# A change to a kernel

A Trainium2 kernel in Tile for eight cores. Each change is traced through the code before it is run; then its result is given, and at the end why.

## The inputs

From the reference program:

~~~python
kernel_name = 'mk_adaln_d2_jaxref_r8_fe2360'
~~~

The reference program's inputs, by name, type and shape, before any split over the cores:

~~~text
L0_attn_x: bfloat16 [8, 512, 128]
L0_attn_w_qkv: bfloat16 [384, 128]
L0_attn_w_proj: bfloat16 [128, 128]
L0_attn_b_proj: bfloat16 [128]
L0_ffn_gamma: bfloat16 [128]
L0_ffn_beta: bfloat16 [128]
L0_ffn_Wg: bfloat16 [8, 128]
L0_ffn_W1: bfloat16 [8, 128, 512]
L0_ffn_b1: bfloat16 [8, 512]
L0_ffn_W2: bfloat16 [8, 512, 128]
L0_ffn_b2: bfloat16 [8, 128]
L0_c: bfloat16 [8, 128]
L0_wmod: bfloat16 [128, 768]
L1_attn_Wq: bfloat16 [128, 128]
L1_attn_bq: bfloat16 [128]
L1_attn_Wk: bfloat16 [128, 128]
L1_attn_bk: bfloat16 [128]
L1_attn_Wv: bfloat16 [128, 1024]
L1_attn_bv: bfloat16 [1024]
L1_attn_gamma: bfloat16 [128]
L1_attn_beta: bfloat16 [128]
L1_ffn_gate_w: bfloat16 [8, 128]
L1_ffn_expert_w: bfloat16 [8, 128, 128]
L1_c: bfloat16 [8, 128]
L1_wmod: bfloat16 [128, 768]
~~~

## The kernel

This version passes the check below.

~~~python
import contextlib
import concourse.tile as tile
from concourse import mybir
import concourse.bass as bass
F32 = mybir.dt.float32
BF = mybir.dt.bfloat16
U32 = mybir.dt.uint32
I32 = mybir.dt.int32
A = mybir.AluOpType
AF = mybir.ActivationFunctionType
ET = mybir.EngineType
X = mybir.AxisListType.X
R8 = ("core_a", "core_b", "hbm")
NoSync = mybir.DependencyInfo(mybir.DependencyClass.NoSync, mybir.DependencyReason.DATA)
def input_shard_spec():
    return {
        "L0_attn_x": (R8, None, None),
        "L0_c": (R8, None),
        "L1_c": (R8, None),
    }
def kernel(tc, ins, outs):
    nc = tc.nc
    V, S, G, T, Y = nc.vector, nc.scalar, nc.gpsimd, nc.tensor, nc.sync
    with contextlib.ExitStack() as st:
        sp = st.enter_context(tc.sbuf_pool(name="sb", bufs=1))
        def sb(shape, dt, name):
            return sp.tile(shape, dt, name=name)
        def after(first, then):
            tc.add_manual_dep(then.ins, first.ins.name, NoSync, reason="order")
        S.preload_act_table_set("natural_log_exp_and_others")
        xt = sb([128, 4, 128], BF, "xt")
        cc_ = sb([128, 2], BF, "cc_")
        wmod = sb([128, 2, 768], BF, "wmod")
        wqkv = sb([128, 3, 128], BF, "wqkv")
        wpr = sb([128, 128], BF, "wpr")
        W1 = sb([128, 8, 512], BF, "W1")
        W2 = sb([128, 8, 4, 128], BF, "W2")
        rows = sb([8, 2, 128], BF, "rows")
        b1r = sb([1, 4096], BF, "b1r")
        b2r = sb([8, 128], BF, "b2r")
        colb = sb([128, 6], BF, "colb")
        bvc = sb([128, 8], BF, "bvc")
        wq = sb([128, 3, 128], BF, "wq")
        wv = sb([128, 1024], BF, "wv")
        ew = sb([128, 8, 128], BF, "ew")
        def col(i, n):
            G.dma_start(out=colb[:, i:i + 1], in_=ins[n].rearrange("(d a) -> d a", a=1))
        Y.dma_start(out=cc_[:, 0:1], in_=ins["L0_c"].rearrange("a d -> d a"))
        S.dma_start(out=xt[:], in_=ins["L0_attn_x"][0].rearrange("(c p) d -> p c d", p=128))
        Y.dma_start(out=wmod[:, 0, :], in_=ins["L0_wmod"][:, :])
        Y.dma_start(out=wqkv[:], in_=ins["L0_attn_w_qkv"].rearrange("(j p) d -> p j d", p=128))
        S.dma_start(out=wpr[:], in_=ins["L0_attn_w_proj"][:, :])
        Y.dma_start(out=b1r[:], in_=ins["L0_ffn_b1"].rearrange("(a e) f -> a (e f)", a=1))
        S.dma_start(out=W1[:, 0:4], in_=ins["L0_ffn_W1"][0:4].rearrange("e d f -> d e f"))
        Y.dma_start(out=rows[:, 0, :], in_=ins["L0_ffn_Wg"][:, :])
        Y.dma_start(out=b2r[:], in_=ins["L0_ffn_b2"][:, :])
        S.dma_start(out=W1[:, 4:8], in_=ins["L0_ffn_W1"][4:8].rearrange("e d f -> d e f"))
        Y.dma_start(out=cc_[:, 1:2], in_=ins["L1_c"].rearrange("a d -> d a"))
        Y.dma_start(out=wmod[:, 1, :], in_=ins["L1_wmod"][:, :])
        Y.dma_start(out=W2[:, 0:4], in_=ins["L0_ffn_W2"][0:4].rearrange("e (k p) d -> p e k d", p=128))
        Y.dma_start(out=wv[:], in_=ins["L1_attn_Wv"][:, :])
        Y.dma_start(out=W2[:, 4:8], in_=ins["L0_ffn_W2"][4:8].rearrange("e (k p) d -> p e k d", p=128))
        Y.dma_start(out=wq[:, 0, :], in_=ins["L1_attn_Wq"][:, :])
        Y.dma_start(out=wq[:, 1, :], in_=ins["L1_attn_Wk"][:, :])
        Y.dma_start(out=ew[:], in_=ins["L1_ffn_expert_w"].rearrange("e f h -> f e h"))
        Y.dma_start(out=rows[:, 1, :], in_=ins["L1_ffn_gate_w"][:, :])
        ident = sb([128, 128], BF, "ident")
        V.memset(ident[:], 0.0)
        G.affine_select(out=ident[:], in_=ident[:], pattern=[[-1, 128]], compare_op=A.not_equal, fill=1.0, base=0, channel_multiplier=1)
        for i, n in enumerate(["L0_ffn_gamma", "L0_ffn_beta"]):
            col(i, n)
        mask = sb([128, 128], BF, "mask")
        V.memset(mask[:], 1.0)
        mk3 = mask[:].rearrange("p (b e) -> p b e", e=8)
        G.affine_select(out=mk3, in_=mk3, pattern=[[-8, 16], [0, 8]], compare_op=A.is_ge, fill=0.0, base=0, channel_multiplier=1)
        G.affine_select(out=mk3, in_=mk3, pattern=[[8, 16], [0, 8]], compare_op=A.is_ge, fill=0.0, base=7, channel_multiplier=-1)
        col(4, "L0_attn_b_proj")
        e127 = sb([128, 1], F32, "e127")
        V.memset(e127[:], 0.0)
        G.affine_select(out=e127[:], in_=e127[:], pattern=[[0, 1]], compare_op=A.not_equal, fill=1.0, base=-127, channel_multiplier=1)
        eps = sb([128, 2], F32, "eps")
        V.memset(eps[:, 0:1], 1e-5)
        V.memset(eps[:, 1:2], 1e-6)
        mhalf = sb([128, 2], F32, "mhalf")
        V.memset(mhalf[:], -0.5)
        L127 = sb([128, 128], BF, "L127")
        V.memset(L127[:], 0.0)
        V.memset(L127[:, 127:128], 1.0)
        onesb = sb([128, 128], BF, "onesb")
        V.memset(onesb[:], 1.0)
        iota8 = sb([128, 8], U32, "iota8")
        G.iota(iota8[:], pattern=[[1, 8]], base=0, channel_multiplier=0)
        ph = st.enter_context(contextlib.ExitStack())
        pp = ph.enter_context(tc.psum_pool(name="ps", bufs=1))
        def psb(dt=F32):
            return pp.tile([128, 512], dt, name="b1", tag="b1", bufs=2)
        silh = sb([128, 2, 2], BF, "silh")
        mod = [sb([128, 6], F32, "mod%d" % l) for l in range(2)]
        modp = [sb([128, 2], F32, "modp%d" % l) for l in range(2)]
        gg = [sb([128, 2], F32, "gg%d" % l) for l in range(2)]
        rbb = [sb([128, 2, 128], F32, "rbb%d" % l) for l in range(2)]
        rbg = [sb([128, 128], F32, "rbg%d" % l) for l in range(2)]
        def mod_layer(l):
            sc = sb([128, 2], F32, "sc%d" % l)
            V.tensor_scalar_max(sc[:, 0:1], cc_[:, l:l + 1], -80.0)
            S.activation(out=sc[:, 1:2], in_=sc[:, 0:1], func=AF.Exp, scale=-1.0)
            sd = sb([128, 2], F32, "sd%d" % l)
            V.tensor_scalar_add(sd[:, 0:1], sc[:, 1:2], 1.0)
            V.reciprocal(out=sd[:, 1:2], in_=sd[:, 0:1])
            sil = sb([128, 1], F32, "sil%d" % l)
            V.tensor_tensor(out=sil[:], in0=sd[:, 1:2], in1=cc_[:, l:l + 1], op=A.mult)
            V.tensor_copy(out=silh[:, l, 0:1], in_=sil[:])
            V.tensor_tensor(out=silh[:, l, 1:2], in0=sil[:], in1=silh[:, l, 0:1], op=A.subtract)
            mp = pp.tile([128, 6, 2], F32, name="mp", tag="b1", bufs=2)
            for j in range(6):
                T.matmul(mp[:, j, :], lhsT=wmod[:, l, j * 128:(j + 1) * 128], rhs=silh[:, l, :], start=True, stop=True)
            V.tensor_reduce(out=mod[l][:], in_=mp[:], axis=X, op=A.add)
            V.tensor_scalar_add(modp[l][:], mod[l][:, 1::3], 1.0)
            sg = sb([128, 2], F32, "sg%d" % l)
            V.tensor_scalar(out=sg[:], in0=mod[l][:, 2::3], scalar1=0.0, scalar2=2.0, op0=A.is_ge, op1=A.mult)
            mg = sb([128, 2], F32, "mg%d" % l)
            V.scalar_tensor_tensor(out=mg[:], in0=mod[l][:, 2::3], scalar=-1.0, in1=mod[l][:, 2::3], op0=A.mult, op1=A.max)
            V.tensor_scalar_max(mg[:], mg[:], 0.25)
            V.scalar_tensor_tensor(out=gg[l][:], in0=sg[:], scalar=-1.0, in1=mg[:], op0=A.add, op1=A.mult)
        def mod_rows(l):
            mb = sb([128, 3], BF, "mb%d" % l)
            c0 = 4 - 3 * l
            V.tensor_copy(out=mb[:, 0:1], in_=mod[l][:, c0:c0 + 1])
            V.tensor_copy(out=mb[:, 1:2], in_=mod[l][:, c0 - 1:c0])
            V.tensor_copy(out=mb[:, 2:3], in_=gg[l][:, 1 - l:2 - l])
            pr = psb()
            for i in range(3):
                T.matmul(pr[:, i * 128:(i + 1) * 128], lhsT=mb[:, i:i + 1].to_broadcast([128, 128]), rhs=ident[:], start=True, stop=True)
            V.tensor_scalar_add(rbb[l][:, 0, :], pr[:, 0:128], 1.0)
            S.copy(out=rbb[l][:, 1, :], in_=pr[:, 128:256])
            S.copy(out=rbg[l][:], in_=pr[:, 256:384])
        def stats(src, cs, nm):
            n = len(cs)
            s6 = sb([128, n, 6], F32, nm + "s")
            mv = sb([128, n, 2], F32, nm + "m")
            for i, c in enumerate(cs):
                V.bn_stats(out=s6[:, i, :], in_=src(c))
            for i, c in enumerate(cs):
                V.bn_aggr(out=mv[:, i, :], in_=s6[:, i, :])
            return mv
        def rstd(mv, n, nm, pool=False):
            r = sb([128, n], F32, nm + "r")
            v = sb([128, n], F32, nm + "v")
            if pool:
                G.tensor_scalar(out=v[:], in0=mv[:, :, 1], scalar1=1e-5, scalar2=None, op0=A.add)
                G.tensor_tensor(out=r[:], in0=v[:], in1=mhalf[:, 0:n], op=A.pow)
            else:
                S.activation(out=v[:], in_=mv[:, :, 1], func=AF.Ln, bias=eps[:, 0:1])
                S.activation(out=r[:], in_=v[:], func=AF.Exp, scale=-0.5)
            return r
        mod_layer(0)
        mv = stats(lambda c: xt[:, c, :], range(4), "l0")
        r = rstd(mv, 4, "l0")
        xh = sb([128, 4, 128], BF, "xh")
        for c in range(4):
            mv_last = V.tensor_scalar(out=xh[:, c, :], in0=xt[:, c, :], scalar1=mv[:, c, 0:1], scalar2=r[:, c:c + 1], op0=A.subtract, op1=A.mult)
        wT = sb([128, 3, 128], BF, "wT")
        pw = psb(BF)
        for j in range(3):
            T.transpose(out=pw[:, j * 128:(j + 1) * 128], in_=wqkv[:, j, :], identity=ident[:])
        V.tensor_copy(out=wT[:].rearrange("p a b -> p (a b)"), in_=pw[:, 0:384])
        hT = sb([128, 512], BF, "hT")
        pt = psb(BF)
        for c in range(4):
            T.transpose(out=pt[:, c * 128:(c + 1) * 128], in_=xh[:, c, :], identity=ident[:])
        V.tensor_scalar(out=hT[:], in0=pt[:], scalar1=modp[0][:, 0:1], scalar2=mod[0][:, 0:1], op0=A.mult, op1=A.add)
        def elu1(ps, name):
            e = sb([128, 512], BF, name + "e")
            S.activation(out=e[:], in_=ps[:], func=AF.Relu, scale=-1.0)
            e2 = sb([128, 512], BF, name + "e2")
            S.activation(out=e2[:], in_=e[:], func=AF.Exp, scale=-1.0)
            q = sb([128, 512], BF, name + "r")
            V.tensor_scalar_max(q[:], ps[:], 0.0)
            o = sb([128, 512], BF, name)
            V.tensor_tensor(out=o[:], in0=q[:], in1=e2[:], op=A.add)
            return o
        pk = pp.tile([128, 1024], F32, name="pk", tag="up", bufs=2)
        for c in range(4):
            T.matmul(pk[:, c * 128:(c + 1) * 128], lhsT=hT[:, c * 128:(c + 1) * 128], rhs=wT[:, 1, :], start=True, stop=True)
        for c in range(4):
            T.matmul(pk[:, 512 + c * 128:512 + (c + 1) * 128], lhsT=hT[:, c * 128:(c + 1) * 128], rhs=wT[:, 2, :], start=True, stop=True)
        pq = pp.tile([128, 1024], F32, name="pq", tag="up", bufs=2)
        T.matmul(pq[:, 0:512], lhsT=wT[:, 0, :], rhs=hT[:], start=True, stop=True)
        kf = elu1(pk[:, 0:512], "kf")
        va = sb([128, 4, 129], BF, "va")
        V.memset(va[:, :, 128:129], 1.0)
        S.copy(out=va[:, :, 0:128], in_=pk[:, 512:1024].rearrange("p (c d) -> p c d", c=4))
        pkv = psb()
        for c in range(4):
            T.matmul(pkv[:, 0:129], lhsT=kf[:, c * 128:(c + 1) * 128], rhs=va[:, c, :], start=(c == 0), stop=(c == 3))
        qf = elu1(pq[:, 0:512], "qf")
        kvs = sb([128, 2, 128], BF, "kvs")
        ks = sb([128, 1], F32, "ks")
        V.tensor_copy(out=ks[:], in_=pkv[:, 128:129])
        V.tensor_scalar(out=kvs[:, 1, :], in0=mask[:], scalar1=ks[:], scalar2=None, op0=A.mult)
        V.tensor_tensor(out=kvs[:, 0, :], in0=pkv[:, 0:128], in1=mask[:], op=A.mult)
        mod_rows(0)
        wps = sb([128, 128], BF, "wps")
        V.tensor_scalar(out=wps[:], in0=wpr[:], scalar1=gg[0][:, 0:1], scalar2=None, op0=A.mult)
        pwp = psb(BF)
        T.transpose(out=pwp[:, 0:128], in_=wps[:], identity=ident[:])
        wpT = sb([128, 128], BF, "wpT")
        S.copy(out=wpT[:], in_=pwp[:, 0:128])
        bpd = sb([128, 128], BF, "bpd")
        bpc = sb([128, 1], F32, "bpc")
        V.tensor_tensor(out=bpc[:], in0=gg[0][:, 0:1], in1=colb[:, 4:5], op=A.mult)
        V.tensor_scalar(out=bpd[:], in0=ident[:], scalar1=bpc[:], scalar2=None, op0=A.mult)
        pnd = pp.tile([128, 1024], F32, name="pnd", tag="up", bufs=2)
        x1 = sb([128, 4, 128], F32, "x1")
        z1 = sb([128, 512], F32, "z1")
        z = sb([128, 512], F32, "z")
        oT = sb([128, 512], BF, "oT")
        T.matmul(pnd[:, 512:1024], lhsT=kvs[:, 1, :], rhs=qf[:], start=True, stop=True)
        T.matmul(pnd[:, 0:512], lhsT=kvs[:, 0, :], rhs=qf[:], start=True, stop=True)
        for hf in range(2):
            sl = slice(hf * 256, hf * 256 + 256)
            S.activation(out=z1[:, sl], in_=pnd[:, 512 + hf * 256:768 + hf * 256], func=AF.Ln, bias=eps[:, 1:2])
            S.activation(out=z[:, sl], in_=z1[:, sl], func=AF.Exp, scale=-1.0)
            V.tensor_tensor(out=oT[:, sl], in0=pnd[:, sl], in1=z[:, sl], op=A.mult)
            px = psb()
            for i in range(2):
                c = 2 * hf + i
                T.matmul(px[:, i * 128:(i + 1) * 128], lhsT=onesb[:], rhs=bpd[:], start=True, stop=False)
                T.matmul(px[:, i * 128:(i + 1) * 128], lhsT=oT[:, c * 128:(c + 1) * 128], rhs=wpT[:], start=False, stop=True)
            V.tensor_tensor(out=x1[:, 2 * hf:2 * hf + 2, :], in0=px[:, 0:256].rearrange("p (c d) -> p c d", c=2), in1=xt[:, 2 * hf:2 * hf + 2, :], op=A.add)
        M0_first = []
        def fold_matrix(i, nm):
            gc = sb([128, 2], F32, nm + "g")
            first = V.tensor_copy(out=gc[:, 0:1], in_=colb[:, i:i + 1])
            V.tensor_tensor(out=gc[:, 1:2], in0=gc[:, 0:1], in1=e127[:], op=A.mult)
            m = sb([128, 128], BF, nm)
            V.tensor_scalar(out=m[:], in0=ident[:], scalar1=gc[:, 0:1], scalar2=gc[:, 1:2], op0=A.mult, op1=A.subtract)
            V.tensor_copy(out=m[:, 127:128], in_=colb[:, i + 1:i + 2])
            M0_first.append(first)
            return m
        M0 = fold_matrix(0, "M0")
        after(mv_last, M0_first[0])
        W1f = sb([128, 8, 512], BF, "W1f")
        for e in range(8):
            p = pp.tile([128, 512], F32, name="pf", tag="y", bufs=2)
            T.matmul(p[:], lhsT=M0[:], rhs=W1[:, e, :], start=True, stop=False)
            T.matmul(p[:], lhsT=L127[0:1, :], rhs=b1r[:, e * 512:(e + 1) * 512], start=False, stop=True)
            S.copy(out=W1f[:, e, :], in_=p[:])
        def adaln(xv, l, cs, nm, h, n, pool):
            k = len(cs)
            mv = stats(xv, cs, nm + "a")
            r = rstd(mv, k, nm + "a", pool)
            t1 = sb([128, k, 128], F32, nm + "t")
            for i, c in enumerate(cs):
                V.scalar_tensor_tensor(out=t1[:, i, :], in0=xv(c), scalar=mv[:, i, 0:1], in1=rbb[l][:, 0, :], op0=A.subtract, op1=A.mult)
            for i, c in enumerate(cs):
                V.scalar_tensor_tensor(out=h[:, c, :], in0=t1[:, i, :], scalar=r[:, i:i + 1], in1=rbb[l][:, 1, :], op0=A.mult, op1=A.add)
            mv = stats(lambda c: h[:, c, :], cs, nm + "b")
            r = rstd(mv, k, nm + "b", pool)
            for i, c in enumerate(cs):
                V.tensor_scalar(out=n[:, c, 0:127], in0=h[:, c, 0:127], scalar1=mv[:, i, 0:1], scalar2=r[:, i:i + 1], op0=A.subtract, op1=A.mult)
        def toT(dst, src, cs):
            p = psb(BF)
            for i, c in enumerate(cs):
                T.transpose(out=p[:, i * 128:(i + 1) * 128], in_=src[:, c, :], identity=ident[:])
            V.tensor_copy(out=dst[:, cs[0] * 128:(cs[-1] + 1) * 128], in_=p[:, 0:128 * len(cs)])
        n0 = sb([128, 4, 128], BF, "n0")
        V.memset(n0[:, :, 127:128], 1.0)
        n1 = sb([128, 4, 128], BF, "n1")
        V.memset(n1[:, :, 127:128], 1.0)
        h0 = sb([128, 4, 128], F32, "h0")
        h1 = sb([128, 4, 128], F32, "h1")
        xnT = sb([128, 512], BF, "xnT")
        nT = sb([128, 512], BF, "nT")
        def gate_T(i, dst, m=None):
            p = psb(BF)
            T.transpose(out=p[:, 0:8], in_=rows[:, i, :], identity=ident[0:8, 0:8])
            if m is None:
                V.tensor_copy(out=dst[:], in_=p[:, 0:8])
                return
            t = sb([128, 8], BF, "gateT%d" % i)
            V.tensor_copy(out=t[:], in_=p[:, 0:8])
            p2 = psb()
            T.matmul(p2[:, 0:8], lhsT=m[:], rhs=t[:], start=True, stop=True)
            V.tensor_copy(out=dst[:], in_=p2[:, 0:8])
        x1v = lambda c: x1[:, c, :]
        adaln(x1v, 0, (0, 1), "f0", h0, n0, False)
        toT(xnT, n0, (0, 1))
        adaln(x1v, 0, (2, 3), "f1", h0, n0, False)
        toT(xnT, n0, (2, 3))
        WgT = sb([128, 8], BF, "WgT")
        gate_T(0, WgT, M0)
        pl = pp.tile([128, 4, 8], F32, name="pl", tag="b1", bufs=2)
        for c in range(4):
            T.matmul(pl[:, c, :], lhsT=xnT[:, c * 128:(c + 1) * 128], rhs=WgT[:], start=True, stop=True)
        lg = sb([128, 4, 8], F32, "lg")
        V.tensor_copy(out=lg[:], in_=pl[:])
        m8 = sb([128, 4, 8], F32, "m8")
        i8 = sb([128, 4, 8], U32, "i8")
        for c in range(4):
            V.max(out=m8[:, c, :], in_=lg[:, c, :])
        m8d = sb([128, 4, 8], F32, "m8d")
        V.tensor_tensor(out=m8d[:], in0=m8[:], in1=m8[:, :, 0:1].to_broadcast([128, 4, 8]), op=A.subtract)
        th = sb([128, 4, 8], F32, "th")
        S.activation(out=th[:], in_=m8d[:], func=AF.Tanh, scale=0.5)
        for c in range(4):
            V.max_index(out=i8[:, c, :], in_max=m8[:, c, :], in_values=lg[:, c, :])
        oh1 = sb([128, 4, 8], F32, "oh1")
        oh2 = sb([128, 4, 8], F32, "oh2")
        iob = iota8[:].unsqueeze(1).to_broadcast([128, 4, 8])
        V.tensor_tensor(out=oh1[:], in0=iob, in1=i8[:, :, 0:1].to_broadcast([128, 4, 8]), op=A.is_equal)
        V.tensor_tensor(out=oh2[:], in0=iob, in1=i8[:, :, 1:2].to_broadcast([128, 4, 8]), op=A.is_equal)
        td = sb([128, 4, 8], F32, "td")
        V.tensor_scalar(out=td[:], in0=th[:], scalar1=-1.0, scalar2=1.0, op0=A.mult, op1=A.add)
        V.reciprocal(out=td[:], in_=td[:])
        ex = sb([128, 4, 8], F32, "ex")
        V.scalar_tensor_tensor(out=ex[:], in0=th[:], scalar=1.0, in1=td[:], op0=A.add, op1=A.mult)
        zz = sb([128, 4], F32, "zz")
        V.tensor_reduce(out=zz[:], in_=ex[:], axis=X, op=A.add)
        dn = sb([128, 4], F32, "dn")
        V.tensor_tensor(out=dn[:], in0=ex[:, :, 0], in1=ex[:, :, 1], op=A.add)
        V.scalar_tensor_tensor(out=dn[:], in0=zz[:], scalar=1e-9, in1=dn[:], op0=A.mult, op1=A.add)
        V.reciprocal(out=dn[:], in_=dn[:])
        g12 = sb([128, 4, 2], F32, "g12")
        V.tensor_tensor(out=g12[:], in0=ex[:, :, 0:2], in1=dn[:].unsqueeze(2).to_broadcast([128, 4, 2]), op=A.mult)
        gts = sb([128, 4, 8], F32, "gts")
        ga1 = sb([128, 4, 8], F32, "ga1")
        ga2 = sb([128, 4, 8], F32, "ga2")
        V.tensor_tensor(out=ga1[:], in0=oh1[:], in1=g12[:, :, 0:1].to_broadcast([128, 4, 8]), op=A.mult)
        V.tensor_tensor(out=ga2[:], in0=oh2[:], in1=g12[:, :, 1:2].to_broadcast([128, 4, 8]), op=A.mult)
        V.tensor_tensor(out=gts[:], in0=ga1[:], in1=ga2[:], op=A.add)
        gtb = sb([128, 4, 8], BF, "gtb")
        V.tensor_copy(out=gtb[:], in_=gts[:])
        acc = [sb([128, 128], F32, "acc%d" % c) for c in range(4)]
        hg = sb([128, 4, 128], F32, "hg")
        def scaleW2(e):
            G.tensor_tensor(out=W2[:, e], in0=W2[:, e], in1=rbg[0][:].unsqueeze(1).to_broadcast([128, 4, 128]), op=A.mult)
        scaleW2(0)
        scaleW2(1)
        for a in (0, 2):
            G.tensor_tensor(out=hg[:, a:a + 2, :], in0=h0[:, a:a + 2, :], in1=rbg[0][:].unsqueeze(1).to_broadcast([128, 2, 128]), op=A.mult)
            for c in (a, a + 1):
                G.tensor_tensor(out=acc[c][:], in0=hg[:, c, :], in1=x1[:, c, :], op=A.add)
            if a == 0:
                for e in range(2, 8):
                    scaleW2(e)
        b2s = sb([8, 128], BF, "b2s")
        V.tensor_tensor(out=b2s[:], in0=b2r[:], in1=rbg[0][0:8, :], op=A.mult)
        gT = sb([8, 512], BF, "gT")
        hp = ph.enter_context(tc.sbuf_pool(name="hid", bufs=3))
        hid = {}
        gelus = []
        def up(k, e):
            t = hp.tile([128, 8, 128], BF, name="hidt")
            p = pp.tile([128, 8, 128], F32, name="pu", tag="up", bufs=2)
            if k == 0:
                for q in range(4):
                    T.matmul(p[:, 2 * q:2 * q + 2, :].rearrange("p a b -> p (a b)"), lhsT=W1f[:, e, q * 128:(q + 1) * 128], rhs=xnT[:, 0:256], start=True, stop=True)
            else:
                for q in range(8):
                    T.matmul(p[:, q, :], lhsT=W1f[:, 2 * e + q // 4, (q % 4) * 128:(q % 4) * 128 + 128], rhs=xnT[:, (k + 1) * 128:(k + 2) * 128], start=True, stop=True)
            gelus.append(S.activation(out=t[:], in_=p[:], func=AF.Gelu_apprx_tanh))
            hid[k, e] = t
        def down(k, e):
            t = hid[k, e]
            p = pp.tile([128, 2, 128], F32, name="py", tag="y", bufs=2)
            for i in range(2):
                for q in range(4):
                    if k == 0:
                        T.matmul(p[:, i, :], lhsT=t[:, 2 * q + i, :], rhs=W2[:, e, q, :], start=(q == 0), stop=(q == 3))
                    else:
                        T.matmul(p[:, i, :], lhsT=t[:, 4 * i + q, :], rhs=W2[:, 2 * e + i, q, :], start=(q == 0), stop=(q == 3))
            for i in range(2):
                c, x = (i, e) if k == 0 else (k + 1, 2 * e + i)
                V.scalar_tensor_tensor(out=acc[c][:], in0=p[:, i, :], scalar=gts[:, c, x:x + 1], in1=acc[c][:], op0=A.mult, op1=A.add)
        def b2_add(hf):
            pg = psb(BF)
            for i in range(2):
                T.transpose(out=pg[0:8, i * 128:(i + 1) * 128], in_=gtb[:, 2 * hf + i, :], identity=ident[:])
            V.tensor_copy(out=gT[:, hf * 256:hf * 256 + 256], in_=pg[0:8, 0:256])
            pb = psb()
            for i in range(2):
                c = 2 * hf + i
                T.matmul(pb[:, i * 128:(i + 1) * 128], lhsT=gT[:, c * 128:(c + 1) * 128], rhs=b2s[:], start=True, stop=True)
                V.tensor_tensor(out=acc[c][:], in0=pb[:, i * 128:(i + 1) * 128], in1=acc[c][:], op=A.add)
        up(0, 0)
        for e in range(1, 8):
            up(0, e)
            down(0, e - 1)
            if e == 3:
                b2_add(0)
            if e == 5:
                b2_add(1)
        mod_layer(1)
        mod_rows(1)
        for i, n in ((2, "L1_attn_gamma"), (3, "L1_attn_beta"), (5, "L1_attn_bq")):
            col(i, n)
        M1 = fold_matrix(2, "M1")
        G.dma_start(out=bvc[:], in_=ins["L1_attn_bv"].rearrange("(d k) -> d k", k=8))
        w4 = sb([128, 128, 4], F32, "w4")
        wv3 = wv[:].rearrange("p (a b) -> p a b", b=8)
        G.tensor_tensor(out=w4[:], in0=wv3[:, :, 0:4], in1=wv3[:, :, 4:8], op=A.add)
        w2_ = sb([128, 128, 2], F32, "w2_")
        G.tensor_tensor(out=w2_[:], in0=w4[:, :, 0:2], in1=w4[:, :, 2:4], op=A.add)
        G.tensor_tensor(out=wq[:, 2, :], in0=w2_[:, :, 0], in1=w2_[:, :, 1], op=A.add)
        bvs = sb([128, 1], F32, "bvs")
        V.tensor_reduce(out=bvs[:], in_=bvc[:], axis=X, op=A.add)
        bqf = sb([128, 1], F32, "bqf")
        V.tensor_copy(out=bqf[:], in_=colb[:, 5:6])
        bd = sb([128, 3, 128], BF, "bd")
        V.tensor_scalar(out=bd[:, 0, :], in0=ident[:], scalar1=bqf[:], scalar2=None, op0=A.mult)
        V.memset(bd[:, 1, :], 0.0)
        V.tensor_scalar(out=bd[:, 2, :], in0=ident[:], scalar1=bvs[:], scalar2=None, op0=A.mult)
        pwq = psb()
        T.matmul(pwq[:, 0:384], lhsT=M1[:], rhs=wq[:].rearrange("p a b -> p (a b)"), start=True, stop=False)
        T.matmul(pwq[:, 0:384], lhsT=L127[:], rhs=bd[:].rearrange("p a b -> p (a b)"), start=False, stop=True)
        wqp = sb([128, 2, 8, 32], BF, "wqp")
        V.memset(wqp[:], 0.0)
        G.affine_select(out=wqp[:, 1, :, 16:17], in_=wqp[:, 1, :, 16:17], pattern=[[0, 8], [0, 1]], compare_op=A.not_equal, fill=1.0, base=-127, channel_multiplier=1)
        V.tensor_scalar(out=wqp[:, :, :, 0:16], in0=pwq[:, 0:256].rearrange("p (w h k) -> p w h k", w=2, h=8), scalar1=0.5, scalar2=None, op0=A.mult)
        wvf = sb([128, 128], BF, "wvf")
        S.copy(out=wvf[:], in_=pwq[:, 256:384])
        ews = sb([128, 8, 128], BF, "ews")
        V.tensor_scalar(out=ews[:], in0=ew[:], scalar1=gg[1][:, 1:2], scalar2=None, op0=A.mult)
        dgb = sb([128, 128], F32, "dgb")
        V.tensor_scalar(out=dgb[:], in0=ident[:], scalar1=gg[1][:, 1:2], scalar2=None, op0=A.mult)
        ewT = sb([128, 8, 128], BF, "ewT")
        for hh in range(2):
            p = psb(BF)
            for e in range(4):
                T.transpose(out=p[:, e * 128:(e + 1) * 128], in_=ews[:, hh * 4 + e, :], identity=ident[:])
            V.tensor_tensor(out=ewT[:, hh * 4:hh * 4 + 4, :], in0=p[:].rearrange("p (a b) -> p a b", a=4), in1=dgb[:].unsqueeze(1).to_broadcast([128, 4, 128]), op=A.add)
        M1b = sb([128, 128], BF, "M1b")
        mbe = sb([128, 1], F32, "mbe")
        V.tensor_tensor(out=mbe[:], in0=modp[1][:, 1:2], in1=e127[:], op=A.mult)
        V.tensor_scalar(out=M1b[:], in0=ident[:], scalar1=modp[1][:, 1:2], scalar2=mbe[:], op0=A.mult, op1=A.subtract)
        V.tensor_copy(out=M1b[:, 127:128], in_=mod[1][:, 3:4])
        ewf = sb([128, 8, 128], BF, "ewf")
        for hh in range(2):
            p = psb()
            T.matmul(p[:], lhsT=M1b[:], rhs=ewT[:, hh * 4:hh * 4 + 4, :].rearrange("p a b -> p (a b)"), start=True, stop=True)
            V.tensor_copy(out=ewf[:, hh * 4:hh * 4 + 4, :].rearrange("p a b -> p (a b)"), in_=p[:])
        gwT = sb([128, 8], BF, "gwT")
        gate_T(1, gwT, M1b)
        hsel = sb([128, 2, 8], BF, "hsel")
        V.memset(hsel[:], 1.0)
        G.affine_select(out=hsel[:], in_=hsel[:], pattern=[[128, 2], [-32, 8]], compare_op=A.is_ge, fill=0.0, base=0, channel_multiplier=1)
        G.affine_select(out=hsel[:], in_=hsel[:], pattern=[[-128, 2], [32, 8]], compare_op=A.is_ge, fill=0.0, base=15, channel_multiplier=-1)
        rowm = sb([128, 4], F32, "rowm")
        V.memset(rowm[:], 0.0)
        G.affine_select(out=rowm[:], in_=rowm[:], pattern=[[-32, 4]], compare_op=A.not_equal, fill=1.0, base=-16, channel_multiplier=1)
        rowc = sb([128, 1], F32, "rowc")
        V.tensor_reduce(out=rowc[:], in_=rowm[:], axis=X, op=A.add)
        PIECES = ((0, 1), (2,), (3,))
        BOUND = 40.0
        qq = sb([128, 2, 512], BF, "qq")
        kk = sb([128, 2, 512], BF, "kk")
        sqr = sb([128, 4, 512], BF, "sqr")
        vp = sb([128, 4, 8, 17], BF, "vp")
        V.memset(vp[:, :, :, 16:17], 1.0)
        qsh = sb([128, 1], F32, "qsh")
        ind = sb([128, 34], BF, "ind")
        V.memset(ind[:], 0.0)
        def qkv(k):
            cs = PIECES[k]
            n = 128 * len(cs)
            lo = 128 * cs[0]
            sl = slice(lo, lo + n)
            pqk = {}
            for w in (1, 0):
                p = psb()
                for g in range(2):
                    T.matmul(p[:, g * n:(g + 1) * n], lhsT=wqp[:, w, 4 * g:4 * g + 4, :].rearrange("p a b -> p (a b)"), rhs=nT[:, sl], start=True, stop=True)
                pqk[w] = p
                if w == 1:
                    V.tensor_copy(out=kk[:, :, sl], in_=p[:, 0:2 * n].rearrange("p (g s) -> p g s", g=2))
                elif k > 0:
                    shifted_q(k, p)
                S.activation(out=sqr[:, 2 * w:2 * w + 2, sl], in_=p[:, 0:2 * n].rearrange("p (g s) -> p g s", g=2), func=AF.Square)
            if k == 0:
                pn = pp.tile([8, 2, 256], F32, name="pn", tag="y", bufs=2)
                for w in range(2):
                    for g in range(2):
                        T.matmul(pn[:, w, :], lhsT=hsel[:, g, :], rhs=sqr[:, 2 * w + g, sl], start=(g == 0), stop=(g == 1))
                shift(pn)
                shifted_q(0, pqk[0])
            else:
                pn = pp.tile([128, 2, 8], F32, name="pn", tag="y", bufs=2)
                for w in range(2):
                    for g in range(2):
                        T.matmul(pn[:, w, :], lhsT=sqr[:, 2 * w + g, sl], rhs=hsel[:, g, :], start=(g == 0), stop=(g == 1))
                V.tensor_scalar(out=ind[:, 16 * k - 14:16 * k + 2], in0=pn[:].rearrange("p a b -> p (a b)"), scalar1=BOUND, scalar2=None, op0=A.is_gt)
            pv = psb()
            for i, c in enumerate(cs):
                T.matmul(pv[:, i * 128:(i + 1) * 128], lhsT=nT[:, c * 128:(c + 1) * 128], rhs=wvf[:], start=True, stop=True)
            S.copy(out=vp[:, cs[0]:cs[-1] + 1, :, 0:16], in_=pv[:, 0:n].rearrange("p (c h k) -> p c h k", c=len(cs), h=8))
        def shifted_q(k, p):
            lo, m = 16 * PIECES[k][0], 16 * len(PIECES[k])
            V.tensor_scalar(out=qq[:].rearrange("p g (b a) -> p g b a", b=8)[:, :, :, lo:lo + m], in0=p[:, 0:16 * m].rearrange("p (g a b) -> p g b a", g=2, b=8), scalar1=qsh[:], scalar2=None, op0=A.add)
        def shift(pn):
            nrm = sb([8, 2], F32, "nrm")
            V.tensor_reduce(out=nrm[:], in_=pn[:], axis=X, op=A.max)
            V.tensor_scalar(out=ind[0:8, 0:2], in0=nrm[:], scalar1=BOUND, scalar2=None, op0=A.is_gt)
            nb = sb([8, 1], BF, "nb")
            V.tensor_scalar(out=nb[:], in0=nrm[:, 0:1], scalar1=nrm[:, 1:2], scalar2=0.51, op0=A.add, op1=A.mult)
            pb = psb()
            T.matmul(pb[:, 0:8], lhsT=nb[:].to_broadcast([8, 128]), rhs=ident[0:8, 0:8], start=True, stop=True)
            ngm = sb([128, 1], F32, "ngm")
            V.tensor_reduce(out=ngm[:], in_=pb[:, 0:8], axis=X, op=A.max, negate=True)
            V.tensor_tensor(out=qsh[:], in0=ngm[:], in1=rowc[:], op=A.mult)
        x2v = lambda c: acc[c][:]
        up(1, 0)
        down(0, 7)
        up(1, 1)
        down(1, 0)
        adaln(x2v, 1, PIECES[0], "g0", h1, n1, True)
        up(1, 2)
        down(1, 1)
        up(1, 3)
        down(1, 2)
        toT(nT, n1, PIECES[0])
        up(2, 0)
        down(1, 3)
        up(2, 1)
        down(2, 0)
        adaln(x2v, 1, PIECES[1], "g1", h1, n1, True)
        qkv(0)
        up(2, 2)
        down(2, 1)
        up(2, 3)
        down(2, 2)
        tl = S.preload_act_table_set("natural_log_exp_and_others")
        after(gelus[-1], tl)
        down(2, 3)
        adaln(x2v, 1, PIECES[2], "g2", h1, n1, False)
        toT(nT, n1, PIECES[1])
        qkv(1)
        toT(nT, n1, PIECES[2])
        qkv(2)
        res = [sb([128, 128], BF, "res%d" % c) for c in range(4)]
        every = [sb([128, 8, 128], BF, "every%d" % c) for c in range(4)]
        P = [sb([128, 2, 4, 8, 64], BF, "P%d" % c) for c in range(4)]
        x3n = [sb([128, 128], BF, "x3n%d" % c) for c in range(4)]
        for c in range(4):
            V.memset(x3n[c][:, 127:128], 1.0)
        prp = ph.enter_context(tc.sbuf_pool(name="pr", bufs=2))
        def probs(c, ts, lo, hi):
            g = c // 2
            n = hi - lo
            ps = pp.tile([128, 2, 512], F32, name="sc", tag="up", bufs=2)
            for k, t in enumerate(ts):
                for i in range(2):
                    j = 32 * ((2 * c + i) % 4)
                    T.matmul(ps[:, i, k * 8 * n:(k + 1) * 8 * n], lhsT=kk[j:j + 32, g, t * 128:(t + 1) * 128], rhs=qq[j:j + 32, g, :].rearrange("p (b a) -> p b a", b=8)[:, :, lo:hi], start=True, stop=True, tile_position=(j, 0))
            src = ps[:, :, 0:len(ts) * 8 * n].rearrange("p i (b a) -> p i b a", a=n)
            dst = P[c][:, :, ts[0]:ts[-1] + 1].rearrange("p i t b a -> p i (t b) a")[:, :, :, lo:hi]
            return S.activation(out=dst, in_=src, func=AF.Exp)
        def first_probs():
            return [probs(c, (0, 1), 0, 32) for c in range(4)]
        after(tl, first_probs()[0])
        pfl = psb()
        T.matmul(pfl[0:1, 0:34], lhsT=onesb[:, 0:1], rhs=ind[:], start=True, stop=True)
        fl = sb([1, 1], I32, "fl")
        V.tensor_reduce(out=fl[:], in_=pfl[0:1, 0:34], axis=X, op=A.max)
        rv = nc.values_load(fl[:], engines=[ET.PE, ET.DVE, ET.Activation], min_val=0, max_val=128)
        with tc.If(rv != 0):
            for g in range(2):
                for b in range(4):
                    bs = slice(b * 128, b * 128 + 128)
                    mp4 = prp.tile([128, 4, 32], BF, name="mp4")
                    V.memset(mp4[:], 0.0)
                    for jj in range(2):
                        ps = pp.tile([128, 2, 512], F32, name="scm", tag="up", bufs=2)
                        for i in range(2):
                            j = 32 * (2 * jj + i)
                            T.matmul(ps[:, i, :], lhsT=qq[j:j + 32, g, bs], rhs=kk[j:j + 32, g, :], start=True, stop=True, tile_position=(j, 0))
                        V.tensor_reduce(out=mp4[:, 2 * jj:2 * jj + 2, 16:17].rearrange("p a b -> p (a b)"), in_=ps[:], axis=X, op=A.max, negate=True)
                    pm = psb()
                    T.matmul(pm[:, 0:128], lhsT=mp4[:].rearrange("p a b -> p (a b)"), rhs=ident[:], start=True, stop=True)
                    V.tensor_tensor(out=qq[:, g, bs], in0=pm[:, 0:128], in1=qq[:, g, bs], op=A.add)
            first_probs()
        for c in range(4):
            probs(c, (0, 1), 32, 48)
            probs(c, (2,), 0, 48)
            probs(c, (0, 1, 2), 48, 64)
            probs(c, (3,), 0, 64)
            po = pp.tile([128, 8, 17], F32, name="po", tag="b1", bufs=2)
            for t in range(4):
                for sr in range(8):
                    for i in range(2):
                        T.matmul(po[64 * i:64 * i + 64, sr, :], lhsT=P[c][:, i, t, sr, :], rhs=vp[:, t, 2 * c + i, :], start=(t == 0 and sr == 0), stop=(t == 3 and sr == 7), skip_group_check=True, tile_position=(0, 64 * i))
            rc = prp.tile([128, 8], F32, name="rc")
            V.reciprocal(out=rc[:], in_=po[:, :, 16])
            at = prp.tile([128, 128], F32, name="at")
            V.tensor_tensor(out=at[:].rearrange("p (a b) -> p a b", a=8), in0=po[:, :, 0:16], in1=rc[:].unsqueeze(2).to_broadcast([128, 8, 16]), op=A.mult)
            ag = prp.tile([128, 128], F32, name="ag")
            (G if c < 3 else V).tensor_tensor(out=ag[:], in0=at[:], in1=rbg[1][:], op=A.mult)
            x3 = prp.tile([128, 128], F32, name="x3")
            V.tensor_tensor(out=x3[:], in0=ag[:], in1=acc[c][:], op=A.add)
            mv = stats(lambda c: x3[:], (c,), "o%d" % c)
            r = rstd(mv, 1, "o%d" % c)
            V.tensor_scalar(out=x3n[c][:, 0:127], in0=x3[:, 0:127], scalar1=mv[:, 0, 0:1], scalar2=r[:], op0=A.subtract, op1=A.mult)
            pT = psb(BF)
            T.transpose(out=pT[:, 0:128], in_=x3n[c][:], identity=ident[:])
            xT = prp.tile([128, 128], BF, name="xT")
            V.tensor_copy(out=xT[:], in_=pT[:, 0:128])
            pgt = psb()
            T.matmul(pgt[:, 0:8], lhsT=xT[:], rhs=gwT[:], start=True, stop=True)
            py = []
            for i in range(2):
                pyi = pp.tile([128, 512], F32, name="py", tag="y", bufs=2)
                T.matmul(pyi[:], lhsT=xT[:], rhs=ewf[:, 4 * i:4 * i + 4, :].rearrange("p a b -> p (a b)"), start=True, stop=True)
                py.append(pyi)
            gs = prp.tile([128, 8], F32, name="gs")
            V.tensor_copy(out=gs[:], in_=pgt[:, 0:8])
            gm = prp.tile([128, 8], F32, name="gm")
            V.max(out=gm[:], in_=gs[:])
            gi = prp.tile([128, 8], U32, name="gi")
            V.max_index(out=gi[:], in_max=gm[:], in_values=gs[:])
            oh = prp.tile([128, 8], F32, name="oh")
            V.tensor_tensor(out=oh[:], in0=iota8[:], in1=gi[:, 0:1].to_broadcast([128, 8]), op=A.is_equal)
            ch = [prp.tile([128, 128], F32, name="ch%d" % i) for i in range(2)]
            for e in range(8):
                yv = py[e // 4][:, (e % 4) * 128:(e % 4) * 128 + 128]
                i = e % 2
                if e == 1:
                    V.tensor_scalar(out=ch[1][:], in0=yv, scalar1=oh[:, e:e + 1], scalar2=None, op0=A.mult)
                else:
                    V.scalar_tensor_tensor(out=ch[i][:], in0=yv, scalar=oh[:, e:e + 1], in1=x3[:] if e == 0 else ch[i][:], op0=A.mult, op1=A.add)
            V.tensor_tensor(out=res[c][:], in0=ch[0][:], in1=ch[1][:], op=A.add)
        with tc.collective(replica_groups=[list(range(8))], shared_outs=[e[:] for e in every], sems=4) as cc:
            for c in range(4):
                cc.remote_dma_broadcast_einops(every[c][:], res[c][:], remote_sem=cc.sems[c], repeat="R p f -> S p R f")
                cc.wait_inc(cc.sems[c], 16, acquire=[every[c][:]])
                Y.dma_start(out=outs[0][:, c * 128:(c + 1) * 128, :].rearrange("r p d -> p r d"), in_=every[c][:])
~~~

## The check

Each version is built for the chip and then run in the instruction-level simulator with its race detector on. The run must end, and the outputs must be finite and agree with the reference within bounds. A version can fail by a data race, a semaphore race, a deadlock, NaN or inf, wrong values, a read of memory that it has not written, or a refusal by the build. The simulator fills memory that was never written with NaN and refuses most reads of bytes that still belong to an earlier tile. Tile gives a tile its slot at its first write; tiles of one tag take their slots in the order in which the code first writes them, while other ready work may be reordered; a deadlock over slots is found when the kernel is built.

## Change 1, to the kernel above

~~~diff
--- before.py
+++ after.py
@@ -36,7 +36,8 @@
         W1 = sb([128, 8, 512], BF, "W1")
         W2 = sb([128, 8, 4, 128], BF, "W2")
         rows = sb([8, 2, 128], BF, "rows")
-        b1r = sb([1, 4096], BF, "b1r")
+        b1r = sb([128, 4096], BF, "b1r")
+        V.memset(b1r[:], 0.0)
         b2r = sb([8, 128], BF, "b2r")
         colb = sb([128, 6], BF, "colb")
         bvc = sb([128, 8], BF, "bvc")
@@ -50,7 +51,7 @@
         Y.dma_start(out=wmod[:, 0, :], in_=ins["L0_wmod"][:, :])
         Y.dma_start(out=wqkv[:], in_=ins["L0_attn_w_qkv"].rearrange("(j p) d -> p j d", p=128))
         S.dma_start(out=wpr[:], in_=ins["L0_attn_w_proj"][:, :])
-        Y.dma_start(out=b1r[:], in_=ins["L0_ffn_b1"].rearrange("(a e) f -> a (e f)", a=1))
+        Y.dma_start(out=b1r[0:1, :], in_=ins["L0_ffn_b1"].rearrange("(a e) f -> a (e f)", a=1))
         S.dma_start(out=W1[:, 0:4], in_=ins["L0_ffn_W1"][0:4].rearrange("e d f -> d e f"))
         Y.dma_start(out=rows[:, 0, :], in_=ins["L0_ffn_Wg"][:, :])
         Y.dma_start(out=b2r[:], in_=ins["L0_ffn_b2"][:, :])
@@ -102,7 +103,9 @@
         rbg = [sb([128, 128], F32, "rbg%d" % l) for l in range(2)]
         def mod_layer(l):
             sc = sb([128, 2], F32, "sc%d" % l)
-            V.tensor_scalar_max(sc[:, 0:1], cc_[:, l:l + 1], -80.0)
+            sc_i = V.tensor_scalar_max(sc[:, 0:1], cc_[:, l:l + 1], -80.0)
+            if l == 1:
+                after(x1_i[1], sc_i)
             S.activation(out=sc[:, 1:2], in_=sc[:, 0:1], func=AF.Exp, scale=-1.0)
             sd = sb([128, 2], F32, "sd%d" % l)
             V.tensor_scalar_add(sd[:, 0:1], sc[:, 1:2], 1.0)
@@ -143,6 +146,7 @@
             for i, c in enumerate(cs):
                 V.bn_aggr(out=mv[:, i, :], in_=s6[:, i, :])
             return mv
+        rst_i = []
         def rstd(mv, n, nm, pool=False):
             r = sb([128, n], F32, nm + "r")
             v = sb([128, n], F32, nm + "v")
@@ -151,7 +155,7 @@
                 G.tensor_tensor(out=r[:], in0=v[:], in1=mhalf[:, 0:n], op=A.pow)
             else:
                 S.activation(out=v[:], in_=mv[:, :, 1], func=AF.Ln, bias=eps[:, 0:1])
-                S.activation(out=r[:], in_=v[:], func=AF.Exp, scale=-0.5)
+                rst_i.append(S.activation(out=r[:], in_=v[:], func=AF.Exp, scale=-0.5))
             return r
         mod_layer(0)
         mv = stats(lambda c: xt[:, c, :], range(4), "l0")
@@ -168,7 +172,7 @@
         pt = psb(BF)
         for c in range(4):
             T.transpose(out=pt[:, c * 128:(c + 1) * 128], in_=xh[:, c, :], identity=ident[:])
-        V.tensor_scalar(out=hT[:], in0=pt[:], scalar1=modp[0][:, 0:1], scalar2=mod[0][:, 0:1], op0=A.mult, op1=A.add)
+        hT_i = V.tensor_scalar(out=hT[:], in0=pt[:], scalar1=modp[0][:, 0:1], scalar2=mod[0][:, 0:1], op0=A.mult, op1=A.add)
         def elu1(ps, name):
             e = sb([128, 512], BF, name + "e")
             S.activation(out=e[:], in_=ps[:], func=AF.Relu, scale=-1.0)
@@ -210,24 +214,25 @@
         bpc = sb([128, 1], F32, "bpc")
         V.tensor_tensor(out=bpc[:], in0=gg[0][:, 0:1], in1=colb[:, 4:5], op=A.mult)
         V.tensor_scalar(out=bpd[:], in0=ident[:], scalar1=bpc[:], scalar2=None, op0=A.mult)
-        pnd = pp.tile([128, 1024], F32, name="pnd", tag="up", bufs=2)
+        pden = pp.tile([128, 1024], F32, name="pden", tag="up", bufs=2)
+        pnum = pp.tile([128, 1024], F32, name="pnum", tag="up", bufs=2)
         x1 = sb([128, 4, 128], F32, "x1")
         z1 = sb([128, 512], F32, "z1")
-        z = sb([128, 512], F32, "z")
-        oT = sb([128, 512], BF, "oT")
-        T.matmul(pnd[:, 512:1024], lhsT=kvs[:, 1, :], rhs=qf[:], start=True, stop=True)
-        T.matmul(pnd[:, 0:512], lhsT=kvs[:, 0, :], rhs=qf[:], start=True, stop=True)
+        zh = [sb([128, 256], F32, "zh%d" % i) for i in range(2)]
+        oT = [sb([128, 256], BF, "oT%d" % i) for i in range(2)]
+        T.matmul(pden[:, 0:512], lhsT=kvs[:, 1, :], rhs=qf[:], start=True, stop=True)
         for hf in range(2):
-            sl = slice(hf * 256, hf * 256 + 256)
-            S.activation(out=z1[:, sl], in_=pnd[:, 512 + hf * 256:768 + hf * 256], func=AF.Ln, bias=eps[:, 1:2])
-            S.activation(out=z[:, sl], in_=z1[:, sl], func=AF.Exp, scale=-1.0)
-            V.tensor_tensor(out=oT[:, sl], in0=pnd[:, sl], in1=z[:, sl], op=A.mult)
+            T.matmul(pnum[:, hf * 512:hf * 512 + 256], lhsT=kvs[:, 0, :], rhs=qf[:, hf * 256:hf * 256 + 256], start=True, stop=True)
+        S.activation(out=z1[:], in_=pden[:, 0:512], func=AF.Ln, bias=eps[:, 1:2])
+        x1_i = []
+        for hf in range(2):
+            S.activation(out=zh[hf][:], in_=z1[:, hf * 256:hf * 256 + 256], func=AF.Exp, scale=-1.0)
+            V.tensor_tensor(out=oT[hf][:], in0=pnum[:, hf * 512:hf * 512 + 256], in1=zh[hf][:], op=A.mult)
             px = psb()
             for i in range(2):
-                c = 2 * hf + i
                 T.matmul(px[:, i * 128:(i + 1) * 128], lhsT=onesb[:], rhs=bpd[:], start=True, stop=False)
-                T.matmul(px[:, i * 128:(i + 1) * 128], lhsT=oT[:, c * 128:(c + 1) * 128], rhs=wpT[:], start=False, stop=True)
-            V.tensor_tensor(out=x1[:, 2 * hf:2 * hf + 2, :], in0=px[:, 0:256].rearrange("p (c d) -> p c d", c=2), in1=xt[:, 2 * hf:2 * hf + 2, :], op=A.add)
+                T.matmul(px[:, i * 128:(i + 1) * 128], lhsT=oT[hf][:, i * 128:(i + 1) * 128], rhs=wpT[:], start=False, stop=True)
+            x1_i.append(V.tensor_tensor(out=x1[:, 2 * hf:2 * hf + 2, :], in0=px[:, 0:256].rearrange("p (c d) -> p c d", c=2), in1=xt[:, 2 * hf:2 * hf + 2, :], op=A.add))
         M0_first = []
         def fold_matrix(i, nm):
             gc = sb([128, 2], F32, nm + "g")
@@ -239,12 +244,12 @@
             M0_first.append(first)
             return m
         M0 = fold_matrix(0, "M0")
-        after(mv_last, M0_first[0])
+        after(hT_i, M0_first[0])
         W1f = sb([128, 8, 512], BF, "W1f")
         for e in range(8):
             p = pp.tile([128, 512], F32, name="pf", tag="y", bufs=2)
             T.matmul(p[:], lhsT=M0[:], rhs=W1[:, e, :], start=True, stop=False)
-            T.matmul(p[:], lhsT=L127[0:1, :], rhs=b1r[:, e * 512:(e + 1) * 512], start=False, stop=True)
+            T.matmul(p[:], lhsT=L127[:], rhs=b1r[:, e * 512:(e + 1) * 512], start=False, stop=True)
             S.copy(out=W1f[:, e, :], in_=p[:])
         def adaln(xv, l, cs, nm, h, n, pool):
             k = len(cs)
@@ -350,6 +355,7 @@
         hp = ph.enter_context(tc.sbuf_pool(name="hid", bufs=3))
         hid = {}
         gelus = []
+        last_rstd = rst_i[-1]
         def up(k, e):
             t = hp.tile([128, 8, 128], BF, name="hidt")
             p = pp.tile([128, 8, 128], F32, name="pu", tag="up", bufs=2)
@@ -360,6 +366,8 @@
                 for q in range(8):
                     T.matmul(p[:, q, :], lhsT=W1f[:, 2 * e + q // 4, (q % 4) * 128:(q % 4) * 128 + 128], rhs=xnT[:, (k + 1) * 128:(k + 2) * 128], start=True, stop=True)
             gelus.append(S.activation(out=t[:], in_=p[:], func=AF.Gelu_apprx_tanh))
+            if len(gelus) == 1:
+                after(last_rstd, gelus[0])
             hid[k, e] = t
         def down(k, e):
             t = hid[k, e]
@@ -396,6 +404,7 @@
         for i, n in ((2, "L1_attn_gamma"), (3, "L1_attn_beta"), (5, "L1_attn_bq")):
             col(i, n)
         M1 = fold_matrix(2, "M1")
+        after(x1_i[1], M0_first[1])
         G.dma_start(out=bvc[:], in_=ins["L1_attn_bv"].rearrange("(d k) -> d k", k=8))
         w4 = sb([128, 128, 4], F32, "w4")
         wv3 = wv[:].rearrange("p (a b) -> p a b", b=8)
@@ -404,9 +413,11 @@
         G.tensor_tensor(out=w2_[:], in0=w4[:, :, 0:2], in1=w4[:, :, 2:4], op=A.add)
         G.tensor_tensor(out=wq[:, 2, :], in0=w2_[:, :, 0], in1=w2_[:, :, 1], op=A.add)
         bvs = sb([128, 1], F32, "bvs")
-        V.tensor_reduce(out=bvs[:], in_=bvc[:], axis=X, op=A.add)
+        bvs_i = V.tensor_reduce(out=bvs[:], in_=bvc[:], axis=X, op=A.add)
         bqf = sb([128, 1], F32, "bqf")
-        V.tensor_copy(out=bqf[:], in_=colb[:, 5:6])
+        after(x1_i[1], bvs_i)
+        bqf_i = V.tensor_copy(out=bqf[:], in_=colb[:, 5:6])
+        after(x1_i[1], bqf_i)
         bd = sb([128, 3, 128], BF, "bd")
         V.tensor_scalar(out=bd[:, 0, :], in0=ident[:], scalar1=bqf[:], scalar2=None, op0=A.mult)
         V.memset(bd[:, 1, :], 0.0)
~~~

### Trace

1. The hunks, in order.
 - `b1r` grows from `[1, 4096]` to `[128, 4096]` BF and gets `V.memset(b1r[:], 0.0)`.
 - The `L0_ffn_b1` DMA now targets `b1r[0:1, :]`.
 - `mod_layer` keeps `sc_i` and, for `l == 1`, adds `after(x1_i[1], sc_i)`.
 - `rstd` collects its Exp instructions in `rst_i`, and `hT_i` names the write of `hT`.
 - `pnd` splits into `pden` and `pnum`, both tag `up`; `z` becomes `zh[2]`, `oT` becomes two tiles; one Ln covers 512 columns; `x1_i` collects the adds.
 - `M0_first[0]` is ordered behind `hT_i`; the bias matmul takes `L127[:]` in place of `L127[0:1, :]`.
 - `gelus[0]` is ordered behind `last_rstd`; `M0_first[1]`, `bvs_i` and `bqf_i` behind `x1_i[1]`.

2. The bias matmul: does a contraction over 128 rows still add b1 once? `L127` is zero except column 127, which is 1 on every partition. Output row m is the sum over k of `L127[k, m] * b1r[k, n]`. For m below 127 it is 0. For m = 127 it is the sum of column n over all 128 rows of `b1r`. Rows 1 to 127 hold 0.0 from the memset and row 0 holds b1, so the sum is b1[n], as before. At e = 0 the slice is 0:512, at e = 4 it is 2048:2560, at e = 7 it is 3584:4096, all inside 4096. Both operands have 128 partitions and the output is 512 fp32, one bank.

3. Are rows 1 to 127 written before the read, and could the memset land after the DMA and wipe row 0? The memset is traced on VectorE right after the tile is made; the DMA `out=b1r[0:1, :]` comes later and overlaps it on partition 0. Tile records that write-after-write pair and places a semaphore wait between the two engines. The matmul depends on both writers. No NaN bytes and no race follow.

4. Space: a `[1, 4096]` BF tile already reserves its 8 KiB on all partitions, so `b1r` adds nothing. `zh` takes 2 x 1024 bytes against 2048 for `z`; `oT` takes 2 x 512 against 1024. SBUF does not grow.

5. PSUM: `pden` and `pnum` are `[128, 1024]` F32, 4 KiB each, two banks. Tag `up` has two bufs, four banks; `b1` two, `y` two; the total stays at 8 banks. The max size of `up` is unchanged.

6. Can the extra `up` tile deadlock? First writes in the tag run pk, pq, pden, pnum, then pu. `pden` needs the slot of pk, whose readers are the Relu and max in `elu1(pk...)` and the copy to `va`. `kvs` already depends on these through `pkv`. `pnum` needs the slot of pq, whose readers are the Relu and max of `elu1(pq...)`; its own operand `qf` depends on them. Neither wait depends on pden or pnum. The first pu then needs pden freed, which the single Ln read does, and the second needs pnum freed, after both multiplies into `oT`. Those multiplies need `zh`, which needs only `z1`. No cycle is found here.

7. Values of the split: trip hf = 0 writes `pnum[:, 0:256]` from `qf[:, 0:256]`; hf = 1 writes `pnum[:, 512:768]` from `qf[:, 256:512]`. These lie in separate banks, so the second `start=True` does not touch the first bank. The reads are `pnum[:, hf * 512:hf * 512 + 256]`, exactly the written ranges; columns 256:512 and 768:1024 are never read. `pden[:, 0:512]` is written whole and read whole; its other half is never read. `zh[hf]` takes `z1` columns 0:256 and 256:512. `oT[hf][:, i * 128:...]` with i = 0, 1 gives chunks 0, 1 and then 2, 3, matching the old `c = 2 * hf + i`. Each multiply has one PSUM input and one SBUF input, which VectorE allows.

8. The px group: for i = 0 the matmul with `start=True` and then the accumulating one write columns 0:128; for i = 1 columns 128:256 start afterwards. The second start clears the bits of the bank while the first group is complete and its data stays. The Trainium skill says `first_mm` clears bits, not data, and MATMULs run in program order. Could the scheduler interleave the two i groups? The lines and their bank are the same kind as before, and same-bank TensorE writes within one tile are kept in queue order by Tile's bank-level tracking.

9. Dangling names: `pnd`, `z` and the removed `c` and `sl` of that loop have no later reader; `qkv` makes its own `sl`, and later loops bind their own `c`. `x1_i` is bound in the kernel body before `mod_layer(1)` is called, and the call for layer 0 skips the branch. `x1_i[1]` exists, since the loop appends twice. `M0_first[1]` is the M1 copy, since `fold_matrix(2, "M1")` is the second call.

10. The NoSync edges: does any join two engines, where an order without a semaphore would mean little, or close a loop? `x1_i[1]`, `sc_i`, the M1 copy, `bvs_i`, `bqf_i`, `hT_i` and the M0 copy are all VectorE. `last_rstd` and `gelus[0]` are both ScalarE. None of them carries data, so correctness does not lean on them.

11. Loops through edges: `hT_i` needs `pt`, `xh` and `mod[0]`, none from M0; `x1` needs nothing from layer 1. For slots, `mp` of `mod_layer(1)` follows the px tiles in tag `b1` in any case. `rst_i[-1]` at that line is the second rstd of f1 (calls so far: l0, then two each in f0 and f1). It depends on x1 columns 2 and 3, `rbb[0]` and `h0`, not on any gelu or pu tile. The pu tiles wait in their two `up` slots until then, and nothing in f1 needs tag `up`. Pool `hid` gets its first tile there, so nothing is held upstream. The M0 delay holds pf in `y`, which no ancestor of `hT` uses.

12. Weighing: the riskiest new access is the full-height read of `b1r` by the bias matmul, closed by `V.memset(b1r[:], 0.0)` together with Tile's tracked overlap with the row-0 DMA. Next is the fourth early tile of tag `up`, closed by `qf` already requiring all reads of pq. What remains is scheduler behaviour under the added edges, for which no printed line shows a cycle. The forecast is that the version passes.

Verdict before the run: it passes the check (chance of passing: 90 in 100).

### Result

The version passed the check.

## Why change 1 passed

A near version deadlocked:

~~~text
concourse.bass_interp.DeadlockException: Deadlock detected!
Tile z1_299 (needed by I-314, InstActivation from kernel.py::229) is waiting for a slot of tag 'z1' (without tag= or offset=, a tile's tag is its name) of pool 'sb' (bufs=1); all of that tag's slots are held by z1_297.
Tile pu_518 (needed by I-519, InstMatmult from kernel.py::364) is waiting for a slot of tag 'up' of pool 'ps' (bufs=2); all of that tag's slots are held by pnum_295, pu_511.
If the tiles on a line above must be live at the same time, raise bufs= for their tag or give some of them another tag.
[cut]
~~~

From that version to this one:

~~~diff
--- before.py
+++ after.py
@@ -219,5 +219,5 @@
         x1 = sb([128, 4, 128], F32, "x1")
         z1 = sb([128, 512], F32, "z1")
-        zh = [sb([128, 256], F32, "z%d" % i) for i in range(2)]
+        zh = [sb([128, 256], F32, "zh%d" % i) for i in range(2)]
         oT = [sb([128, 256], BF, "oT%d" % i) for i in range(2)]
         T.matmul(pden[:, 0:512], lhsT=kvs[:, 1, :], rhs=qf[:], start=True, stop=True)
~~~

The easiest place to break is a tile name. `sb` calls `sp.tile(shape, dt, name=name)` in a pool with `bufs=1`, and the message states the rule: "without tag= or offset=, a tile's tag is its name". Two tiles with one name therefore share one slot.

The change splits `z` into two tiles made in a loop, beside the existing `z1 = sb([128, 512], F32, "z1")`. This version names them `"zh%d" % i`, giving zh0 and zh1, which no other tile bears.

The near version wrote `"z%d" % i`, so `zh[1]` was also tagged z1. The Exp for `hf = 1` writes `zh[1]` and reads `z1[:, 256:512]`. It needed the slot still held by its own source: z1_299, needed by the activation I-314, waited on z1_297, which could be released only after that activation.

The second message line follows from it. Without `zh[1]` the second multiply into `oT[1]` never reads `pnum`, so pnum_295 keeps its `up` slot; pu_511 holds the other and pu_518 waits.

With distinct names the chain drains: `pden` is freed by the one Ln and `pnum` by the two multiplies. The bias row stays right because `V.memset(b1r[:], 0.0)` fills rows 1 to 127 before the full-height matmul.

On a chip. No chip run of this version is shown, and a pass in the simulator leaves that open.

The trace in hindsight. The forecast was right, but the place where the near version broke went unexamined. Step 4 counted bytes for `zh` and step 9 checked Python names; neither compared the tile names zh0 and zh1 with z1, though these are the tags. Step 6 came closest: it says the multiplies need `zh`, "which needs only `z1`", and leaves out the slot that `zh[1]` itself takes.

Steps 2, 3, 5 and 7 recount correctly: one nonzero row of `b1r`, 4 + 2 + 2 = 8 banks, `pnum` ranges 0:256 and 512:768. The pass settles the doubt left in step 12 about cycles under the added edges. Step 8 leaned partly on likeness to the earlier lines.

To carry over. When a tile is split into several with generated names in a `bufs=1` pool, and the tiles pass no tag=, offset= or bufs= of their own, expand every name and compare it with the other names in that pool: an equal name is then a shared slot, and it deadlocks if one instruction reads the old tile and first writes the new one.
